# A change to a kernel

A Trainium2 kernel in Tile for eight cores. Each change is traced through the code before it is run; then its result is given, and at the end why.

## The inputs

From the reference program:

~~~python
kernel_name = 'mk_vit_tower_postln_d1_tok_img768_r4_ac5911'
~~~

The reference program's inputs, by name, type and shape, before any split over the cores:

~~~text
x: bfloat16 [32, 64, 64, 3]
L0_tok_W: bfloat16 [768, 192]
L0_tok_b: bfloat16 [192]
L0_tok_pos_emb: bfloat16 [16, 192]
L0_attn_Wq: bfloat16 [192, 192]
L0_attn_bq: bfloat16 [192]
L0_attn_Wk: bfloat16 [192, 192]
L0_attn_bk: bfloat16 [192]
L0_attn_Wv: bfloat16 [192, 192]
L0_attn_bv: bfloat16 [192]
L0_attn_Wout: bfloat16 [192, 192]
L0_attn_bout: bfloat16 [192]
L0_ffn_W1: bfloat16 [8, 192, 768]
L0_ffn_b1: bfloat16 [8, 768]
L0_ffn_W2: bfloat16 [8, 768, 192]
L0_ffn_b2: bfloat16 [8, 192]
L0_ffn_Wr: bfloat16 [192, 8]
L0_ffn_br: bfloat16 [8]
~~~

## The kernel

This version passes the check below.

~~~python
import numpy as np
import concourse.bass as bass
from concourse import mybir
BF = mybir.dt.bfloat16
F32 = mybir.dt.float32
AF = mybir.ActivationFunctionType
ALU = mybir.AluOpType
AX = mybir.AxisListType
ALLC = ("core_a", "core_b", "hbm")
GROUPS = [list(range(8))]
BANK = 2048
def input_shard_spec():
    return {
        "x": (None, ("core_a", "core_b"), "hbm", None),
        "L0_tok_pos_emb": (ALLC, None),
        "L0_ffn_W1": (ALLC, None, None),
        "L0_ffn_b1": (ALLC, None),
        "L0_ffn_W2": (ALLC, None, None),
    }
WARM = [18, 0, 6, 9, 0, 3, 3]
def _consts():
    c = np.zeros((128, 18), np.float32)
    p = np.arange(128)
    c[:, 0] = (p // 16) % 2 == 0
    c[:, 1] = (p // 16) % 2 == 1
    c[:, 2:18] = (p[:, None] % 16) == np.arange(16)[None, :]
    return c
def kernel(tc, ins, outs):
    nc = tc.nc
    ET = mybir.EngineType
    consts = nc.inline_tensor(_consts(), name="consts")
    with tc.sbuf_pool(name="sb", bufs=1) as sb, tc.psum_pool(name="ps", bufs=1) as ps:
        with tc.manual_schedule(engines={ET.PE, ET.Activation, ET.DVE, ET.Pool}):
            _emit(tc, nc, ins, outs, consts, sb, ps)
def _emit(tc, nc, ins, outs, consts, sb, ps):
    def S(name, shape, dt=BF):
        return sb.tile(shape, dt, name=name)
    def P(name, shape, bank, dt=F32):
        return ps.tile(shape, dt, name=name, offset=bank * BANK)
    cst = S("cst", [128, 18], F32)
    ident = S("ident", [128, 128])
    X = S("X", [128, 4, 2, 48])
    Wtok = S("Wtok", [99, 4, 2, 192])
    xT = S("xT", [99, 2, 4, 64])
    Wnat = [S(f"Wnat{i}", [96, 2, 192]) for i in range(4)]
    WT = [S(f"WT{i}", [97, 2, 192]) for i in range(4)]
    Wr = S("Wr", [128, 2, 8])
    brr = S("brr", [64, 8])
    W1a = S("W1a", [128, 768])
    W1b = S("W1b", [128, 768])
    b1p = S("b1p", [128, 768])
    ones = S("ones", [128, 512])
    W2 = S("W2", [128, 6, 192])
    b2r = S("b2r", [128, 192])
    names = ["L0_attn_Wk", "L0_attn_Wq", "L0_attn_Wv", "L0_attn_Wout"]
    bnames = ["L0_attn_bk", "L0_attn_bq", "L0_attn_bv", "L0_attn_bout"]
    def ldW(i):
        nc.sync.dma_start(out=Wnat[i][:], in_=ins[names[i]].rearrange("(t p) e -> p t e", p=96))
    nc.sync.dma_start(out=X[:].rearrange("p r w c -> p (r w c)"), in_=ins["x"].rearrange("i (g r) w c -> (i g) (r w c)", g=4))
    ldW(1)
    Wtd = ins["L0_tok_W"].rearrange("(g p r) e -> p g (r e)", g=4, r=2)
    for g in (0, 2):
        nc.sync.dma_start(out=Wtok[0:96, g : g + 2].rearrange("p g r e -> p g (r e)"), in_=Wtd[:, g : g + 2])
    ldW(0)
    nc.sync.dma_start(out=Wtok[96:98, 3, 1, :], in_=ins["L0_tok_pos_emb"][:, :])
    nc.sync.dma_start(out=Wtok[98:99, 3, 1, :], in_=ins["L0_tok_b"][:].unsqueeze(0))
    nc.sync.dma_start(out=cst[:], in_=consts[:, :])
    ldW(2)
    ldW(3)
    W1d = ins["L0_ffn_W1"][0]
    nc.sync.dma_start(out=W1a[:], in_=W1d[0:128, :])
    nc.sync.dma_start(out=W1b[0:64, :], in_=W1d[128:192, :])
    nc.sync.dma_start(out=W1b[64:128, :], in_=W1d[128:192, :])
    nc.sync.dma_start(out=W2[:], in_=ins["L0_ffn_W2"][0].rearrange("(p k) d -> p k d", k=6))
    nc.vector.memset(ident[:], 0.0)
    nc.vector.memset(xT[96:99, 1, 3, :], 1.0)
    nc.gpsimd.affine_select(
        out=ident[:], in_=ident[:], compare_op=ALU.not_equal, fill=1.0, base=0, pattern=[[-1, 128]], channel_multiplier=1
    )
    nc.gpsimd.tensor_copy(
        xT[96:98, 1, 3, :].rearrange("p (w i) -> p w i", w=2), ident[96:98, 96:98].unsqueeze(2).to_broadcast([2, 2, 32])
    )
    for i in (1, 0, 2, 3):
        nc.gpsimd.dma_start(out=WT[i][96:97, 1, :], in_=ins[bnames[i]][:].unsqueeze(0))
    nc.gpsimd.dma_start(out=Wr[:, 0, :], in_=ins["L0_ffn_Wr"][0:128, :])
    nc.gpsimd.dma_start(out=Wr[0:64, 1, :], in_=ins["L0_ffn_Wr"][128:192, :])
    nc.gpsimd.dma_start(out=brr[:], in_=ins["L0_ffn_br"][:].unsqueeze(0).to_broadcast([64, 8]))
    nc.gpsimd.memset(b1p[:], 0.0)
    nc.gpsimd.dma_start(out=b1p[0:1, :], in_=ins["L0_ffn_b1"][:, :])
    nc.gpsimd.dma_start(out=b2r[:], in_=ins["L0_ffn_b2"][:, :].unsqueeze(1).to_broadcast([8, 16, 192]))
    hT = S("hT", [97, 2, 64])
    attnT = S("attnT", [97, 2, 64])
    hsA = S("hsA", [128, 64])
    hsB = S("hsB", [128, 64])
    everyA = [S(f"everyA{h}", [128, 8, 32]) for h in range(2)]
    everyB = S("everyB", [128, 8, 64])
    Vx = S("Vx", [128, 6, 4, 17])
    Wx = S("Wx", [128, 480])
    econst = S("econst", [64, 8], F32)
    junk = S("junk", [128, 128])
    nc.vector.memset(junk[:], 0.0)
    dps = [P("dpa", [128, 128], 3), P("dpb", [128, 128], 1), P("dpc", [128, 128], 0)]
    def warm(n, w=0):
        for _ in range(n):
            nc.tensor.matmul(dps[w][:], junk[:], junk[:], start=True, stop=True)
    nc.vector.memset(hT[96:97, 1, :], 1.0)
    nc.vector.memset(attnT[96:97, 1, :], 1.0)
    nc.vector.memset(Vx[:], 0.0)
    for g in range(4):
        nc.vector.memset(Vx[32 * g : 32 * g + 32, :, g, 16], 1.0)
    nc.vector.memset(ones[:], 1.0)
    A = S("A", [128, 8, 16])
    nc.vector.memset(A[64:128], 0.0)
    epsc = S("epsc", [64, 1], F32)
    nc.vector.memset(epsc[:], 1e-5)
    maskS = cst[0:96, 0:2]
    maskD = cst[0:64, 2:18]
    nc.scalar.preload_act_table_set("exp_and_friends")
    warm(WARM[0])
    X2 = [S(f"X2{w}", [128, 192]) for w in range(2)]
    xps = [P(f"xps{r}", [96, 2, 128], r, BF) for r in range(2)]
    for w in range(2):
        nc.vector.tensor_copy(X2[w][:].rearrange("p (r c) -> p r c", r=4), X[:, :, w, :])
    for r in range(2):
        for w in range(2):
            nc.tensor.transpose(xps[r][:, w, :], X2[w][:, r::2], ident[:])
    for g in (0, 2):
        for r in range(2):
            src = xps[r][:].rearrange("p w (i g) -> p g w i", g=4)[:, g : g + 2]
            dst = xT[0:96, r, g : g + 2].rearrange("p g (w i) -> p g w i", w=2)
            if r == 1:
                nc.scalar.copy(dst, src)
            else:
                nc.vector.tensor_copy(dst, src)
    nc.vector.memset(Wx[:], 0.0)
    nc.vector.memset(econst[:], float(np.e))
    def wtrans(i, tiles):
        for ti in range(2):
            for to in range(2):
                nc.tensor.transpose(
                    tiles[ti][:, to * 96 : to * 96 + 96], Wnat[i][:, to, ti * 96 : ti * 96 + 96], ident[0:96, 0:96]
                )
    def kk(t):
        return 96 + t
    wq = P("wq", [96, 2, 192], 6, BF)
    wk = [P(f"wk{i}", [96, 192], 4 + i, BF) for i in range(2)]
    wv = P("wv", [96, 2, 192], 3, BF)
    wo = P("wo", [96, 2, 192], 4, BF)
    wtrans(1, [wq[:, 0], wq[:, 1]])
    nc.scalar.copy(WT[1][0:96], wq[:])
    warm(WARM[1])
    hps = [P("hps0", [96, 96], 2), P("hps1", [96, 96], 0)]
    xTf = xT[:].rearrange("p r g k -> p (r g k)")
    order = [(g, r) for gg in (0, 2) for r in (0, 1) for g in (gg, gg + 1)]
    def emb(t, i):
        g, r = order[i]
        n, cols = (99, 64) if i == 7 else (96, 96)
        off = (4 * r + g) * 64
        nc.tensor.matmul(
            hps[t][:, 0:cols],
            Wtok[0:n, g, r, t * 96 : t * 96 + 96],
            xTf[0:n, off : off + cols],
            start=i == 0,
            stop=i == 7,
        )
    for t in range(2):
        for i in range(7):
            emb(t, i)
    for t in range(2):
        emb(t, 7)
    nc.vector.tensor_copy(hT[0:96, 0, :], hps[0][:, 0:64])
    nc.scalar.copy(hT[0:96, 1, :], hps[1][:, 0:64])
    wtrans(0, wk)
    nc.scalar.copy(WT[0][0:96, 0], wk[0][:])
    nc.vector.tensor_copy(WT[0][0:96, 1], wk[1][:])
    kps = P("kps", [96, 2, 64], 0)
    qps = P("qps", [96, 2, 64], 1)
    qTm = S("qTm", [96, 2, 2, 64])
    kT = S("kT", [96, 2, 64])
    def proj(i, dst):
        for to in range(2):
            for t in range(2):
                nc.tensor.matmul(
                    dst[:, to, :], WT[i][0 : kk(t), t, to * 96 : to * 96 + 96], hT[0 : kk(t), t, :], start=t == 0, stop=t == 1
                )
    proj(1, qps)
    nc.vector.tensor_tensor(
        out=qTm[:],
        in0=qps[:].unsqueeze(1).to_broadcast([96, 2, 2, 64]),
        in1=maskS.unsqueeze(2).unsqueeze(3).to_broadcast([96, 2, 2, 64]),
        op=ALU.mult,
    )
    proj(0, kps)
    wtrans(2, [wv[:, 0], wv[:, 1]])
    nc.scalar.copy(kT[:], kps[:])
    nc.vector.tensor_copy(WT[2][0:96], wv[:])
    wtrans(3, [wo[:, 0], wo[:, 1]])
    nc.scalar.copy(WT[3][0:96], wo[:])
    def vproj():
        for hh in range(2):
            for t in range(2):
                nc.tensor.matmul(
                    vps[64 * hh : 64 * hh + 64, :],
                    hT[0 : kk(t), t, :],
                    WT[2][0 : kk(t), t, hh * 96 : hh * 96 + 96],
                    start=t == 0,
                    stop=t == 1,
                )
    vps = P("vps", [128, 96], 2)
    rps = P("rps", [64, 192], 3)
    def embN(lo, hi):
        for i in range(lo, hi):
            g, r = order[i]
            n = 99 if i == 7 else 96
            nc.tensor.matmul(rps[:], xT[0:n, r, g, :], Wtok[0:n, g, r, :], start=i == 0, stop=False)
    sps = P("sps", [128, 3, 512], 5)
    for hh in range(2):
        for w in range(2):
            g = 2 * hh + w
            for j in range(3):
                for p in range(2):
                    nc.tensor.matmul(
                        sps[32 * g : 32 * g + 32, j, 32 * p : 32 * p + 32],
                        qTm[32 * j : 32 * j + 32, p, hh, 32 * w : 32 * w + 32],
                        kT[32 * j : 32 * j + 32, hh, 32 * w : 32 * w + 32],
                        start=True,
                        stop=True,
                    )
    vproj()
    sview = sps[:, :, 0:64].rearrange("p j (s k) -> p j s k", s=2)
    smax = S("smax", [128, 3, 2], F32)
    nc.vector.tensor_reduce(out=smax[:], in_=sview, axis=AX.X, op=ALU.max)
    sd = S("sd", [128, 3, 2, 32], F32)
    nc.vector.tensor_tensor(out=sd[:], in0=sview, in1=smax[:].unsqueeze(3).to_broadcast([128, 3, 2, 32]), op=ALU.subtract)
    for g in range(4):
        nc.scalar.copy(Vx[32 * g : 32 * g + 32, :, g, 0:16], vps[32 * g : 32 * g + 32, :].rearrange("p (h d) -> p h d", d=16))
    E = S("E", [128, 192])
    nc.scalar.activation(E[:], sd[:].rearrange("p j s k -> p (j s k)"), AF.Exp, scale=0.25)
    nc.scalar.preload_act_table_set("sqrt_and_friends")
    embN(0, 8)
    warm(WARM[2], 1)
    PT = S("PT", [128, 192])
    nc.vector.transpose(PT[:], E[:])
    avp = P("avp", [96, 2, 4, 17], 0)
    for j in range(3):
        for s in range(2):
            h = 2 * j + s
            nc.tensor.matmul(avp[32 * j : 32 * j + 32, s, :, :], PT[:, 32 * h : 32 * h + 32], Vx[:, h, :, :], start=True, stop=True)
    warm(WARM[3], 1)
    rec = S("rec", [96, 2, 4], F32)
    nc.vector.reciprocal(rec[:], avp[:, :, :, 16])
    an = S("an", [96, 4, 2, 16])
    nc.vector.tensor_tensor(
        out=an[:].rearrange("p g s d -> p s g d"),
        in0=avp[:, :, :, 0:16],
        in1=rec[:].unsqueeze(3).to_broadcast([96, 2, 4, 16]),
        op=ALU.mult,
    )
    nc.vector.transpose(attnT[0:96].rearrange("p t k -> p (t k)"), an[:].rearrange("p g s d -> p (g s d)"))
    for t in range(2):
        nc.tensor.matmul(rps[:], attnT[0 : kk(t), t, :], WT[3][0 : kk(t), t, :], start=False, stop=t == 1)
    fps = [P(f"fps{k}", [128, 512], (4, 5, 6, 7, 2, 3)[k]) for k in range(6)]
    b1v = b1p[:].rearrange("d (p k) -> d k p", k=6)
    def bias(k):
        nc.tensor.matmul(fps[k][:], b1v[:, k, :], ones[:], start=True, stop=False)
    for k in range(5):
        bias(k)
    def ln_stats(src, cent, nm):
        st = S("st" + nm, [64, 6], F32)
        mv = S("mv" + nm, [64, 2], F32)
        nc.vector.bn_stats(st[:], src)
        nc.vector.bn_aggr(mv[:], st[:])
        nc.vector.tensor_scalar(out=cent, in0=src, scalar1=mv[:, 0:1], scalar2=None, op0=ALU.subtract)
        return mv
    def rstd_of(mv, nm):
        std = S("std" + nm, [64, 1], F32)
        rstd = S("rstd" + nm, [64, 1], F32)
        nc.scalar.activation(std[:], mv[:, 1:2], AF.Sqrt, bias=epsc[:])
        nc.vector.reciprocal(rstd[:], std[:])
        return rstd
    rc = S("rc", [64, 192])
    mv = ln_stats(rps[:], rc[:], "a")
    rstd = rstd_of(mv, "a")
    dg = S("dg", [64, 64])
    nc.vector.tensor_scalar(out=dg[:], in0=ident[0:64, 0:64], scalar1=rstd[:], scalar2=None, op0=ALU.mult)
    tpA = P("tpA", [128, 64], 1)
    tpB = P("tpB", [128, 64], 0)
    nc.tensor.matmul(tpA[:], rc[:, 0:128], dg[:], start=True, stop=True)
    nc.tensor.matmul(tpB[0:64, :], rc[:, 128:192], dg[:], start=True, stop=True)
    nc.tensor.matmul(tpB[64:128, :], rc[:, 128:192], dg[:], start=True, stop=True)
    nc.scalar.copy(hsA[:], tpA[:])
    nc.vector.tensor_copy(hsB[:], tpB[:])
    nc.scalar.preload_act_table_set("gelu_apprx_tanh_and_others")
    with tc.collective(
        replica_groups=GROUPS, shared_outs=[everyA[0][:], everyA[1][:], everyB[:]], sems=3, stream="x"
    ) as cc:
        for i, (e, h) in enumerate(((everyA[0], hsA[:, 0:32]), (everyA[1], hsA[:, 32:64]), (everyB, hsB[:]))):
            inc = cc.remote_dma_broadcast_einops(e[:], h, remote_sem=cc.sems[i], repeat="R p f -> S p R f")
        for i, e in enumerate((everyA[0], everyA[1], everyB)):
            cc.wait_inc(cc.sems[i], inc, acquire=[e[:]])
    bias(5)
    warm(WARM[5], 2)
    lps = P("lps", [64, 8], 1)
    nc.tensor.matmul(lps[:], hsA[:], Wr[:, 0, :], start=True, stop=False)
    nc.tensor.matmul(lps[:], hsB[0:64, :], Wr[0:64, 1, :], start=False, stop=True)
    warm(WARM[6], 2)
    lg = S("lg", [64, 8], F32)
    top = S("top", [64, 8], F32)
    ld = S("ld", [64, 8], F32)
    ee = S("ee", [64, 8], F32)
    esum = S("esum", [64, 1], F32)
    erec = S("erec", [64, 1], F32)
    gm = S("gm", [64, 8], F32)
    nc.vector.tensor_tensor(out=lg[:], in0=lps[:], in1=brr[:], op=ALU.add)
    nc.vector.max(top[:], lg[:])
    nc.vector.tensor_scalar(out=ld[:], in0=lg[:], scalar1=top[:, 0:1], scalar2=None, op0=ALU.subtract)
    nc.gpsimd.tensor_tensor(out=ee[:], in0=econst[:], in1=ld[:], op=ALU.pow)
    nc.vector.reduce_sum(esum[:], ee[:], axis=AX.X)
    nc.vector.reciprocal(erec[:], esum[:])
    nc.vector.scalar_tensor_tensor(out=gm[:], in0=lg[:], scalar=top[:, 1:2], in1=ee[:], op0=ALU.is_ge, op1=ALU.mult)
    nc.vector.scalar_tensor_tensor(
        out=A[0:64],
        in0=gm[:].unsqueeze(2).to_broadcast([64, 8, 16]),
        scalar=erec[:],
        in1=maskD.unsqueeze(1).to_broadcast([64, 8, 16]),
        op0=ALU.mult,
        op1=ALU.mult,
    )
    Wf = S("Wf", [128, 64])
    dgp = S("dgp", [64, 64])
    nc.vector.tensor_copy(
        dgp[:].rearrange("p (h w a) -> p w h a", h=2, w=2), dg[:].rearrange("p (w h a) -> p w h a", w=2, h=2)
    )
    hid = S("hid", [128, 6, 512])
    pieces = ((0, 1), (2,), (3,))
    ysb = [S(f"ysb{i}", [128, len(p), 192]) for i, p in enumerate(pieces)]
    z = [S(f"z{i}", [128, len(p), 192]) for i, p in enumerate(pieces)]
    where = {m: (i, p.index(m)) for i, p in enumerate(pieces) for m in p}
    yps = [P(f"yps{m}", [128, 192], (0, 1, 4, 5)[m]) for m in range(4)]
    W1av = W1a[:].rearrange("d (p k) -> d k p", k=6)
    W1bv = W1b[:].rearrange("d (p k) -> d k p", k=6)
    def passA(k, h):
        nc.tensor.matmul(
            fps[k][:].rearrange("p (s w i) -> p s w i", s=8, w=2)[:, :, h, :], W1av[:, k, :], everyA[h][:], start=False, stop=k >= 2 and h == 1
        )
    def passB(pr):
        for i in range(2):
            h = slice(64 * i, 64 * i + 64)
            nc.tensor.matmul(fps[2 * pr + i][:], W1bv[h, 2 * pr + i, :], everyB[h], start=False, stop=pr == 0)
    def gelu(k):
        nc.scalar.activation(
            hid[:, k, :].rearrange("p (m s a) -> p s m a", m=4, s=8),
            fps[k][:].rearrange("p (s m a) -> p s m a", s=8, m=4),
            AF.Gelu_apprx_tanh,
        )
    def ffn2(k, ms=range(4)):
        for m in ms:
            nc.tensor.matmul(yps[m][:], hid[:, k, m * 128 : m * 128 + 128], W2[:, k, :], start=k == 0, stop=k == 5)
    for h in range(2):
        for k in range(2):
            passA(k, h)
    passB(0)
    gelu(0)
    gelu(1)
    passB(1)
    passB(2)
    for k in (2, 3, 4):
        passA(k, 0)
        passA(k, 1)
        gelu(k)
    ffn2(0)
    passA(5, 0)
    passA(5, 1)
    gelu(5)
    ffn2(1)
    ffn2(2)
    wps2 = P("wps2", [128, 128], 6)
    nc.tensor.matmul(wps2[:, 0:64], A[:].rearrange("p r a -> p (r a)"), ident[:, 0:64], start=True, stop=True)
    nc.vector.tensor_copy(
        Wf[:].rearrange("p (h w a) -> p w h a", h=2, w=2), wps2[:, 0:64].rearrange("p (w h a) -> p w h a", w=2, h=2)
    )
    for lo, x, src in ((0, 240, wps2[:, 0:96]), (96, 48, wps2[:, 16:48])):
        nc.vector.tensor_copy(
            Wx[:, lo : lo + 2 * x].rearrange("p (m x) -> p m x", m=2)[:, :, 0:16],
            src.rearrange("p (m x) -> p m x", m=2)[:, :, 0:16],
        )
    for m in range(4):
        for k in (3, 4, 5):
            ffn2(k, [m])
        i, o = where[m]
        if m % 2 == 0:
            nc.vector.tensor_copy(ysb[i][:, o, :], yps[m][:])
        else:
            nc.scalar.copy(ysb[i][:, o, :], yps[m][:])
    nc.scalar.preload_act_table_set("sqrt_and_friends")
    cps = P("cps", [64, 192], 7)
    nc.tensor.matmul(cps[:], dgp[:], rc[:], start=True, stop=False)
    nc.tensor.matmul(cps[:], Wf[:], b2r[:], start=False, stop=False)
    with tc.collective(replica_groups=GROUPS, shared_outs=[t[:] for t in z], sems=len(pieces), stream="x") as cc:
        for i in range(len(pieces)):
            inc = cc.remote_dma_broadcast_einops(
                z[i][:], ysb[i][:], remote_sem=cc.sems[i], rearrange="R (S a) m c -> S (R a) m c"
            )
        for i in range(len(pieces)):
            cc.wait_inc(cc.sems[i], inc, acquire=[z[i][:]])
    for m in range(4):
        i, o = where[m]
        nc.tensor.matmul(cps[:], Wx[:, 64 * m : 64 * m + 64], z[i][:, o, :], start=False, stop=m == 3)
    cent = S("cent", [64, 192])
    mv2 = ln_stats(cps[:], cent[:], "b")
    rstd2 = rstd_of(mv2, "b")
    fin = S("fin", [64, 192])
    nc.vector.tensor_scalar(out=fin[:], in0=cent[:], scalar1=rstd2[:], scalar2=None, op0=ALU.mult)
    outr = [S(f"outr{h}", [16, 8, 2, 192]) for h in range(2)]
    with tc.collective(replica_groups=GROUPS, shared_outs=[outr[0][:], outr[1][:]], sems=2, stream="x") as cc:
        for h in range(2):
            inc = cc.remote_dma_broadcast_einops(
                outr[h][:], fin[32 * h : 32 * h + 32, :], remote_sem=cc.sems[h], repeat="R (w p) f -> S p R w f", sizes={"w": 2}
            )
        for h in range(2):
            cc.wait_inc(cc.sems[h], inc, acquire=[outr[h][:]])
    for h in range(2):
        nc.sync.dma_start(
            out=outs[0][16 * h : 16 * h + 16].rearrange("i n d -> i (n d)"), in_=outr[h][:].rearrange("p r w f -> p (r w f)")
        )
~~~

## The check

Each version is built for the chip and then run in the instruction-level simulator with its race detector on. The run must end, and the outputs must be finite and agree with the reference within bounds. A version can fail by a data race, a semaphore race, a deadlock, NaN or inf, wrong values, a read of memory that it has not written, or a refusal by the build. The simulator fills memory that was never written with NaN and refuses most reads of bytes that still belong to an earlier tile. Tile gives a tile its slot at its first write; tiles of one tag take their slots in the order in which the code first writes them, while other ready work may be reordered; a deadlock over slots is found when the kernel is built. The race detector takes semaphore waits and drains, with what follows from them, as order. Queue order serves between TensorE's matmuls and transposes, except in the row-tile case below; on another engine it does not order a compute instruction's write after an earlier compute instruction's read, whatever the distance. It also counts as data races, when nothing orders them, two engines on one PSUM bank and 32-partition quadrant, reads included; two matmuls from different row tiles of one tiling mode into one bank and quadrant; and two Pool instructions in which different Q7 cores both read or both write the same 16 partitions, the cores being counted from each operand's start partition. A wait on an engine's compute instruction covers its earlier compute instructions. Most reads of SBUF or PSUM bytes last written under another tensor's name are refused, padding included.

## Change 1, to the kernel above

~~~diff
--- before.py
+++ after.py
@@ -17,7 +17,7 @@
         "L0_ffn_b1": (ALLC, None),
         "L0_ffn_W2": (ALLC, None, None),
     }
-WARM = [18, 0, 6, 9, 0, 3, 3]
+WARM = [18, 0, 15, 9, 0, 3, 3]
 def _consts():
     c = np.zeros((128, 18), np.float32)
     p = np.arange(128)
@@ -25,6 +25,9 @@
     c[:, 1] = (p // 16) % 2 == 1
     c[:, 2:18] = (p[:, None] % 16) == np.arange(16)[None, :]
     return c
+def _bf16(v):
+    bits = np.array([v], np.float32).view(np.uint32) & np.uint32(0xFFFF0000)
+    return float(bits.view(np.float32)[0])
 def kernel(tc, ins, outs):
     nc = tc.nc
     ET = mybir.EngineType
@@ -42,7 +45,7 @@
     X = S("X", [128, 4, 2, 48])
     Wtok = S("Wtok", [99, 4, 2, 192])
     xT = S("xT", [99, 2, 4, 64])
-    Wnat = [S(f"Wnat{i}", [96, 2, 192]) for i in range(4)]
+    Wnat = [S(f"Wnat{i}", [96, 2, 193 if i == 3 else 192]) for i in range(4)]
     WT = [S(f"WT{i}", [97, 2, 192]) for i in range(4)]
     Wr = S("Wr", [128, 2, 8])
     brr = S("brr", [64, 8])
@@ -55,7 +58,7 @@
     names = ["L0_attn_Wk", "L0_attn_Wq", "L0_attn_Wv", "L0_attn_Wout"]
     bnames = ["L0_attn_bk", "L0_attn_bq", "L0_attn_bv", "L0_attn_bout"]
     def ldW(i):
-        nc.sync.dma_start(out=Wnat[i][:], in_=ins[names[i]].rearrange("(t p) e -> p t e", p=96))
+        nc.sync.dma_start(out=Wnat[i][:, :, 0:192], in_=ins[names[i]].rearrange("(t p) e -> p t e", p=96))
     nc.sync.dma_start(out=X[:].rearrange("p r w c -> p (r w c)"), in_=ins["x"].rearrange("i (g r) w c -> (i g) (r w c)", g=4))
     ldW(1)
     Wtd = ins["L0_tok_W"].rearrange("(g p r) e -> p g (r e)", g=4, r=2)
@@ -72,6 +75,7 @@
     nc.sync.dma_start(out=W1b[0:64, :], in_=W1d[128:192, :])
     nc.sync.dma_start(out=W1b[64:128, :], in_=W1d[128:192, :])
     nc.sync.dma_start(out=W2[:], in_=ins["L0_ffn_W2"][0].rearrange("(p k) d -> p k d", k=6))
+    C3 = S("C3", [96, 2, 192])
     nc.vector.memset(ident[:], 0.0)
     nc.vector.memset(xT[96:99, 1, 3, :], 1.0)
     nc.gpsimd.affine_select(
@@ -80,14 +84,8 @@
     nc.gpsimd.tensor_copy(
         xT[96:98, 1, 3, :].rearrange("p (w i) -> p w i", w=2), ident[96:98, 96:98].unsqueeze(2).to_broadcast([2, 2, 32])
     )
-    for i in (1, 0, 2, 3):
+    for i in (1, 0, 2):
         nc.gpsimd.dma_start(out=WT[i][96:97, 1, :], in_=ins[bnames[i]][:].unsqueeze(0))
-    nc.gpsimd.dma_start(out=Wr[:, 0, :], in_=ins["L0_ffn_Wr"][0:128, :])
-    nc.gpsimd.dma_start(out=Wr[0:64, 1, :], in_=ins["L0_ffn_Wr"][128:192, :])
-    nc.gpsimd.dma_start(out=brr[:], in_=ins["L0_ffn_br"][:].unsqueeze(0).to_broadcast([64, 8]))
-    nc.gpsimd.memset(b1p[:], 0.0)
-    nc.gpsimd.dma_start(out=b1p[0:1, :], in_=ins["L0_ffn_b1"][:, :])
-    nc.gpsimd.dma_start(out=b2r[:], in_=ins["L0_ffn_b2"][:, :].unsqueeze(1).to_broadcast([8, 16, 192]))
     hT = S("hT", [97, 2, 64])
     attnT = S("attnT", [97, 2, 64])
     hsA = S("hsA", [128, 64])
@@ -111,8 +109,26 @@
     nc.vector.memset(ones[:], 1.0)
     A = S("A", [128, 8, 16])
     nc.vector.memset(A[64:128], 0.0)
-    epsc = S("epsc", [64, 1], F32)
-    nc.vector.memset(epsc[:], 1e-5)
+    nc.vector.memset(C3[:], -1.0 / 64)
+    epsc = S("epsc", [128, 2])
+    nc.vector.memset(epsc[:], 0.0)
+    for col, left in enumerate((np.sqrt(192 * 9e-5), np.sqrt(192 * 1e-5))):
+        for row in (0, 32, 64):
+            part = _bf16(left)
+            nc.vector.memset(epsc[row : row + 1, col : col + 1], part)
+            left -= part
+    nc.gpsimd.affine_select(
+        out=C3[:], in_=C3[:], compare_op=ALU.not_equal, fill=191.0 / 64, base=0, pattern=[[96, 2], [-1, 192]], channel_multiplier=1
+    )
+    nc.gpsimd.dma_start(
+        out=Wnat[3][:, :, 192:193], in_=ins[bnames[3]].rearrange("(t p o) -> p t o", t=2, o=1), allow_slow_non_contiguous=True
+    )
+    nc.gpsimd.dma_start(out=Wr[:, 0, :], in_=ins["L0_ffn_Wr"][0:128, :])
+    nc.gpsimd.dma_start(out=Wr[0:64, 1, :], in_=ins["L0_ffn_Wr"][128:192, :])
+    nc.gpsimd.dma_start(out=brr[:], in_=ins["L0_ffn_br"][:].unsqueeze(0).to_broadcast([64, 8]))
+    nc.gpsimd.memset(b1p[:], 0.0)
+    nc.gpsimd.dma_start(out=b1p[0:1, :], in_=ins["L0_ffn_b1"][:, :])
+    nc.gpsimd.dma_start(out=b2r[:], in_=ins["L0_ffn_b2"][:, :].unsqueeze(1).to_broadcast([8, 16, 192]))
     maskS = cst[0:96, 0:2]
     maskD = cst[0:64, 2:18]
     nc.scalar.preload_act_table_set("exp_and_friends")
@@ -145,7 +161,7 @@
     wq = P("wq", [96, 2, 192], 6, BF)
     wk = [P(f"wk{i}", [96, 192], 4 + i, BF) for i in range(2)]
     wv = P("wv", [96, 2, 192], 3, BF)
-    wo = P("wo", [96, 2, 192], 4, BF)
+    wo = P("wo", [97, 2, 192], 4)
     wtrans(1, [wq[:, 0], wq[:, 1]])
     nc.scalar.copy(WT[1][0:96], wq[:])
     warm(WARM[1])
@@ -194,8 +210,12 @@
     wtrans(2, [wv[:, 0], wv[:, 1]])
     nc.scalar.copy(kT[:], kps[:])
     nc.vector.tensor_copy(WT[2][0:96], wv[:])
-    wtrans(3, [wo[:, 0], wo[:, 1]])
-    nc.scalar.copy(WT[3][0:96], wo[:])
+    for ti in range(2):
+        for to in range(2):
+            nc.tensor.matmul(
+                wo[:, ti, :], Wnat[3][:, to, ti * 96 : ti * 96 + 97], C3[:, to, :], start=to == 0, stop=to == 1
+            )
+    nc.scalar.copy(WT[3][:], wo[:])
     def vproj():
         for hh in range(2):
             for t in range(2):
@@ -207,12 +227,7 @@
                     stop=t == 1,
                 )
     vps = P("vps", [128, 96], 2)
-    rps = P("rps", [64, 192], 3)
-    def embN(lo, hi):
-        for i in range(lo, hi):
-            g, r = order[i]
-            n = 99 if i == 7 else 96
-            nc.tensor.matmul(rps[:], xT[0:n, r, g, :], Wtok[0:n, g, r, :], start=i == 0, stop=False)
+    rps = P("rps", [64, 193], 3)
     sps = P("sps", [128, 3, 512], 5)
     for hh in range(2):
         for w in range(2):
@@ -237,7 +252,9 @@
     E = S("E", [128, 192])
     nc.scalar.activation(E[:], sd[:].rearrange("p j s k -> p (j s k)"), AF.Exp, scale=0.25)
     nc.scalar.preload_act_table_set("sqrt_and_friends")
-    embN(0, 8)
+    for t in range(2):
+        nc.tensor.matmul(rps[:, 0:192], hT[0:96, t, :], C3[:, t, :], start=t == 0, stop=False)
+    nc.tensor.matmul(rps[:, 192:193], ones[:, 0:64], epsc[:, 0:1], start=False, stop=False)
     warm(WARM[2], 1)
     PT = S("PT", [128, 192])
     nc.vector.transpose(PT[:], E[:])
@@ -258,29 +275,25 @@
     )
     nc.vector.transpose(attnT[0:96].rearrange("p t k -> p (t k)"), an[:].rearrange("p g s d -> p (g s d)"))
     for t in range(2):
-        nc.tensor.matmul(rps[:], attnT[0 : kk(t), t, :], WT[3][0 : kk(t), t, :], start=False, stop=t == 1)
+        nc.tensor.matmul(rps[:, 0:192], attnT[0 : kk(t), t, :], WT[3][0 : kk(t), t, :], start=False, stop=t == 1)
     fps = [P(f"fps{k}", [128, 512], (4, 5, 6, 7, 2, 3)[k]) for k in range(6)]
     b1v = b1p[:].rearrange("d (p k) -> d k p", k=6)
     def bias(k):
         nc.tensor.matmul(fps[k][:], b1v[:, k, :], ones[:], start=True, stop=False)
     for k in range(5):
         bias(k)
-    def ln_stats(src, cent, nm):
-        st = S("st" + nm, [64, 6], F32)
-        mv = S("mv" + nm, [64, 2], F32)
-        nc.vector.bn_stats(st[:], src)
-        nc.vector.bn_aggr(mv[:], st[:])
-        nc.vector.tensor_scalar(out=cent, in0=src, scalar1=mv[:, 0:1], scalar2=None, op0=ALU.subtract)
-        return mv
-    def rstd_of(mv, nm):
+    def rstd_of(src, cent, nm):
+        sq = S("sq" + nm, [64, 193])
+        ss = S("ss" + nm, [64, 1], F32)
         std = S("std" + nm, [64, 1], F32)
         rstd = S("rstd" + nm, [64, 1], F32)
-        nc.scalar.activation(std[:], mv[:, 1:2], AF.Sqrt, bias=epsc[:])
+        nc.scalar.activation(sq[:], src, AF.Square, accum_out=ss[:])
+        nc.scalar.activation(std[:], ss[:], AF.Sqrt, scale=1.0 / 192)
+        nc.vector.tensor_copy(cent, src[:, 0:192])
         nc.vector.reciprocal(rstd[:], std[:])
         return rstd
     rc = S("rc", [64, 192])
-    mv = ln_stats(rps[:], rc[:], "a")
-    rstd = rstd_of(mv, "a")
+    rstd = rstd_of(rps[:], rc[:], "a")
     dg = S("dg", [64, 64])
     nc.vector.tensor_scalar(out=dg[:], in0=ident[0:64, 0:64], scalar1=rstd[:], scalar2=None, op0=ALU.mult)
     tpA = P("tpA", [128, 64], 1)
@@ -298,6 +311,10 @@
             inc = cc.remote_dma_broadcast_einops(e[:], h, remote_sem=cc.sems[i], repeat="R p f -> S p R f")
         for i, e in enumerate((everyA[0], everyA[1], everyB)):
             cc.wait_inc(cc.sems[i], inc, acquire=[e[:]])
+    w2m = S("w2m", [128, 7], F32)
+    W2c = S("W2c", [128, 6, 192])
+    b2c = S("b2c", [128, 192])
+    nc.vector.reduce_sum(w2m[:, 0:3], W2[:, 0:3], axis=AX.X)
     bias(5)
     warm(WARM[5], 2)
     lps = P("lps", [64, 8], 1)
@@ -315,6 +332,11 @@
     nc.vector.max(top[:], lg[:])
     nc.vector.tensor_scalar(out=ld[:], in0=lg[:], scalar1=top[:, 0:1], scalar2=None, op0=ALU.subtract)
     nc.gpsimd.tensor_tensor(out=ee[:], in0=econst[:], in1=ld[:], op=ALU.pow)
+    nc.vector.reduce_sum(w2m[:, 3:6], W2[:, 3:6], axis=AX.X)
+    nc.vector.reduce_sum(w2m[:, 6:7], b2r[:], axis=AX.X)
+    nc.vector.tensor_scalar(out=w2m[:], in0=w2m[:], scalar1=1.0 / 192, scalar2=None, op0=ALU.mult)
+    for k in range(6):
+        nc.vector.tensor_scalar(out=W2c[:, k, :], in0=W2[:, k, :], scalar1=w2m[:, k : k + 1], scalar2=None, op0=ALU.subtract)
     nc.vector.reduce_sum(esum[:], ee[:], axis=AX.X)
     nc.vector.reciprocal(erec[:], esum[:])
     nc.vector.scalar_tensor_tensor(out=gm[:], in0=lg[:], scalar=top[:, 1:2], in1=ee[:], op0=ALU.is_ge, op1=ALU.mult)
@@ -326,6 +348,7 @@
         op0=ALU.mult,
         op1=ALU.mult,
     )
+    nc.vector.tensor_scalar(out=b2c[:], in0=b2r[:], scalar1=w2m[:, 6:7], scalar2=None, op0=ALU.subtract)
     Wf = S("Wf", [128, 64])
     dgp = S("dgp", [64, 64])
     nc.vector.tensor_copy(
@@ -355,7 +378,7 @@
         )
     def ffn2(k, ms=range(4)):
         for m in ms:
-            nc.tensor.matmul(yps[m][:], hid[:, k, m * 128 : m * 128 + 128], W2[:, k, :], start=k == 0, stop=k == 5)
+            nc.tensor.matmul(yps[m][:], hid[:, k, m * 128 : m * 128 + 128], W2c[:, k, :], start=k == 0, stop=k == 5)
     for h in range(2):
         for k in range(2):
             passA(k, h)
@@ -393,9 +416,10 @@
         else:
             nc.scalar.copy(ysb[i][:, o, :], yps[m][:])
     nc.scalar.preload_act_table_set("sqrt_and_friends")
-    cps = P("cps", [64, 192], 7)
-    nc.tensor.matmul(cps[:], dgp[:], rc[:], start=True, stop=False)
-    nc.tensor.matmul(cps[:], Wf[:], b2r[:], start=False, stop=False)
+    cps = P("cps", [64, 193], 7)
+    nc.tensor.matmul(cps[:, 0:192], dgp[:], rc[:], start=True, stop=False)
+    nc.tensor.matmul(cps[:, 192:193], ones[:, 0:64], epsc[:, 1:2], start=False, stop=False)
+    nc.tensor.matmul(cps[:, 0:192], Wf[:], b2c[:], start=False, stop=False)
     with tc.collective(replica_groups=GROUPS, shared_outs=[t[:] for t in z], sems=len(pieces), stream="x") as cc:
         for i in range(len(pieces)):
             inc = cc.remote_dma_broadcast_einops(
@@ -405,10 +429,9 @@
             cc.wait_inc(cc.sems[i], inc, acquire=[z[i][:]])
     for m in range(4):
         i, o = where[m]
-        nc.tensor.matmul(cps[:], Wx[:, 64 * m : 64 * m + 64], z[i][:, o, :], start=False, stop=m == 3)
+        nc.tensor.matmul(cps[:, 0:192], Wx[:, 64 * m : 64 * m + 64], z[i][:, o, :], start=False, stop=m == 3)
     cent = S("cent", [64, 192])
-    mv2 = ln_stats(cps[:], cent[:], "b")
-    rstd2 = rstd_of(mv2, "b")
+    rstd2 = rstd_of(cps[:], cent[:], "b")
     fin = S("fin", [64, 192])
     nc.vector.tensor_scalar(out=fin[:], in0=cent[:], scalar1=rstd2[:], scalar2=None, op0=ALU.mult)
     outr = [S(f"outr{h}", [16, 8, 2, 192]) for h in range(2)]
~~~

### Trace

1. Hunks in order.
- `WARM[2]` 6 to 15: more dummy matmuls into `dps[1]`, bank 1.
- `_bf16` is a host helper.
- `Wnat[3]` grows to [96,2,193]; `ldW` writes columns 0:192.
- `C3` [96,2,192] is new.
- `WT[3]`'s bias DMA goes; the Pool DMAs and the `b1p` memset move later.
- `epsc` becomes bf16 [128,2]; `C3` gets a memset and an `affine_select`; a DMA fills `Wnat[3]` column 192.
- `wo` becomes fp32 [97,2,192] in bank 4, made by four matmuls.
- `rps` (bank 3) and `cps` (bank 7) become [64,193]; `embN` goes.
- `ln_stats` goes; `rstd_of` uses Square with `accum_out`, then Sqrt.
- `w2m`, `W2c`, `b2c` are new; `ffn2` and `cps` read the centred copies.

2. `C3` contents. The memset gives -1/64. The select evaluates p + 96t - e and fills 191/64 where it is 0. At p=0,t=0 that is e=0; at p=5,t=1, e=101; at p=95,t=1, e=191. So `C3` = 3(I - J/192) with row 96t+p. 191 needs eight significant bits, so both values are exact in bf16. DVE writes before Pool reads the same tile, a dependency that Tile turns into a semaphore.

3. Do the Q7 cores clash on the new select? It starts at partition 0 and covers 96, so cores 0 to 5 read and write their own 16 partitions. The earlier `tensor_copy` to `xT[96:98]` and from `ident[96:98]` has core 0 on partitions 96 and 97, outside 0 to 95. The `ident` select has the same core mapping as the new one. The `b1p` memset writes other bytes and still follows the `xT` copy. No pair overlaps. Pool now waits on DVE's memset, and the DVE instructions ahead of it are memsets that need nothing from Pool, so no cycle forms.

4. `Wnat[3]` bytes. The sync DMA writes [0:192] in both t blocks; the Pool DMA writes column 192 from a [192] bias seen as [96,2,1]. These are disjoint and complete. The destination keeps partitions in dim 0 and has no repeated element. Its single-element runs are slow, which the call's flag declares. Block 1 starts at byte 386, a multiple of 2, so bf16 alignment holds.

5. `wo`. For ti=0 the stationary columns are 0:97; for ti=1 they are 96:193, the last being 192, the final column. K=96, M=97, N=192. Row e of block ti is sum over o of W[o,96ti+e]·C3[o,:], the scaled centred transpose. Row 96 of block 1 is the centred bias; row 96 of block 0 is an ordinary weight column, and `WT[3][0:kk(0)]` stops at 96, so nobody reads it. Each block is 768 bytes, 1536 in all, one bank. The second `start` clears bits after the first group has finished. `nc.scalar.copy(WT[3][:], wo[:])` reads 97×2×192, all written as `wo`, and thereby fills row 96, which the removed DMA used to fill. The first `wo` matmul overlaps `wk0`'s bytes, so it waits for ACT's copy out of bank 4; the second block follows in PE order.

6. `rps`. `hT[0:96,t]` times `C3[:,t]` gives 3 times the centred embedding; `hT` already holds position and token bias through `emb`. Token order matches the old `xT[.., r, g, :]`, since `emb` streams the same columns. Attention adds 3 times its centred projection.

7. Column 192 is written with `start=False` only. Does it add to unwritten NaN, or to old data in bank 7? The Trainium skill's PSUM page states that a first matmul clears the bits of the whole 2 KiB bank in the quadrants it writes, and that a matmul without it overwrites where the bit is clear. `start=t == 0` on `rps[:, 0:192]` covers quadrants 0 and 1, and the column matmul also writes partitions 0:64. It overwrites. For `cps` the `dgp` matmul does the same before `epsc[:, 1:2]`. No later `start` falls in either bank before the read. The absent `stop` on that column changes nothing in the data.

8. Value of the column: `ones` is 1.0 on all 128 rows, `epsc` is zero but for rows 0, 32, 64, whose three truncated parts add to sqrt(192·9e-5), or sqrt(192·1e-5) in column 1. Memset starts 0, 32 and 64 are quadrant starts. Squared, this adds 192·9e-5 to the sum of squares; Sqrt with scale 1/192 gives 3·sqrt(var+1e-5), and `rc` holds 3 times the centred value, so the product is right. In `cps` no factor 3 remains, because `dg` carried 1/3; column 1 fits.

9. Is `rps` read by two engines at once? ACT reads `src` in Square, DVE reads `src[:, 0:192]` in `tensor_copy`: one bank, the same quadrants, a collision even as reads. The old code read it on DVE alone. Tile's bank tracker serializes any same-bank pair of two engines within a tensor, and both name one tile, so the copy waits for Square. The same holds for `cps`. `fps[5]` later writes bank 3 over `rps`'s bytes and so waits for both readers.

10. Row tiles. In `rps`, K is 96, 128, 96 and 97, all of the full-array mode. In `cps`, K=64 from `dgp` is followed by K=128 from `ones`; the old code already had K=64 then K=128 from `Wf`, and the rule names different row tiles of one mode, which these are not.

11. `rstd_of` operands. `sq` is bf16 [64,193] in SBUF and `ss` is fp32, so accumulation is not low precision. Sqrt reads `ss` after Square on ACT, a tile dependency with its semaphore. The skill's ScalarE page lists cheap functions as filler in every set and places a load where one is needed, so Square after the sqrt preload gives right values.

12. `w2m`. Columns 0:3, 3:6 and 6:7 are all written before the in-place scaling; output is fp32. `W2c[:, k]` subtracts each row's mean for k=0..5, and all six are written before `ffn2(0)`. `b2c` uses column 6 over 128 rows and is written before the `Wf` matmul. All inputs start at partition 0. LN1's output has zero mean, so the total is centred and dropping the mean subtraction is sound.

13. Precision. The residual now passes through bf16 `hT` instead of an fp32 second accumulation, and rounded `WT[3]` and `W2c` leave small means. Both are of bf16 size, like the roundings already in `rc` and `hsA`. A near tie in `is_ge` on the router could flip an expert; the printed lines cannot exclude it.

14. `warm(WARM[2], 1)` has 15 trips into bank 1 after `qps` was consumed; `tpA` follows on PE. Only the count changes.

15. Weighing: no certain fault was found. The riskiest new access is the pair of reads of `rps[:]` on ACT and DVE, closed by same-tensor bank serialization; next is the `start=False` column, closed by the bank-wide clear. What remains is routing sensitivity and unseen builder arguments. The forecast is a pass.

Verdict before the run: it passes the check (chance of passing: 81 in 100).

### Result

The version passed the check.

## Why change 1 passed

A near version read memory that it had not written, or went out of bounds:

~~~text
concourse.bass_interp.WorkerFailure: Worker process crashed during simulation: 1 (exit code 1), 2 (exit code 1), 3 (exit code 1), 4 (exit code 1), 5 (exit code 1), 6 (exit code 1), 8 (exit code 1)
Worker 1 raised RuntimeError: Attempt to read data for sbuf tensor C3_137 (id: 27) accessed memory that's uninitialized
(The other workers' errors are in this exception's `raised`, and on stderr.)
~~~

From that version to this one:

~~~diff
--- before.py
+++ after.py
@@ -87,16 +87,4 @@
     for i in (1, 0, 2):
         nc.gpsimd.dma_start(out=WT[i][96:97, 1, :], in_=ins[bnames[i]][:].unsqueeze(0))
-    nc.gpsimd.affine_select(
-        out=C3[:], in_=C3[:], compare_op=ALU.not_equal, fill=191.0 / 64, base=0, pattern=[[96, 2], [-1, 192]], channel_multiplier=1
-    )
-    nc.gpsimd.dma_start(
-        out=Wnat[3][:, :, 192:193], in_=ins[bnames[3]].rearrange("(t p o) -> p t o", t=2, o=1), allow_slow_non_contiguous=True
-    )
-    nc.gpsimd.dma_start(out=Wr[:, 0, :], in_=ins["L0_ffn_Wr"][0:128, :])
-    nc.gpsimd.dma_start(out=Wr[0:64, 1, :], in_=ins["L0_ffn_Wr"][128:192, :])
-    nc.gpsimd.dma_start(out=brr[:], in_=ins["L0_ffn_br"][:].unsqueeze(0).to_broadcast([64, 8]))
-    nc.gpsimd.memset(b1p[:], 0.0)
-    nc.gpsimd.dma_start(out=b1p[0:1, :], in_=ins["L0_ffn_b1"][:, :])
-    nc.gpsimd.dma_start(out=b2r[:], in_=ins["L0_ffn_b2"][:, :].unsqueeze(1).to_broadcast([8, 16, 192]))
     hT = S("hT", [97, 2, 64])
     attnT = S("attnT", [97, 2, 64])
@@ -130,4 +118,16 @@
             nc.vector.memset(epsc[row : row + 1, col : col + 1], part)
             left -= part
+    nc.gpsimd.affine_select(
+        out=C3[:], in_=C3[:], compare_op=ALU.not_equal, fill=191.0 / 64, base=0, pattern=[[96, 2], [-1, 192]], channel_multiplier=1
+    )
+    nc.gpsimd.dma_start(
+        out=Wnat[3][:, :, 192:193], in_=ins[bnames[3]].rearrange("(t p o) -> p t o", t=2, o=1), allow_slow_non_contiguous=True
+    )
+    nc.gpsimd.dma_start(out=Wr[:, 0, :], in_=ins["L0_ffn_Wr"][0:128, :])
+    nc.gpsimd.dma_start(out=Wr[0:64, 1, :], in_=ins["L0_ffn_Wr"][128:192, :])
+    nc.gpsimd.dma_start(out=brr[:], in_=ins["L0_ffn_br"][:].unsqueeze(0).to_broadcast([64, 8]))
+    nc.gpsimd.memset(b1p[:], 0.0)
+    nc.gpsimd.dma_start(out=b1p[0:1, :], in_=ins["L0_ffn_b1"][:, :])
+    nc.gpsimd.dma_start(out=b2r[:], in_=ins["L0_ffn_b2"][:, :].unsqueeze(1).to_broadcast([8, 16, 192]))
     maskS = cst[0:96, 0:2]
     maskD = cst[0:64, 2:18]
~~~

The change could most easily have broken at `C3`. Its `affine_select` has `in_=C3[:]`: it keeps the input wherever p + 96t - e is not 0 and puts 191/64 only on the diagonal, so nearly every element must already hold -1/64. What keeps it right is `nc.vector.memset(C3[:], -1.0 / 64)`, which stands above the select in this version. The memset covers all [96, 2, 192], and the dependency on the tile makes Pool wait for DVE.

The near version's message, "Attempt to read data for sbuf tensor C3_137 ... memory that's uninitialized", fits the moved block. There the select stood straight after the bias DMAs, ahead of the `epsc` loop and, as the moved lines place it, ahead of the memset. Tile derives dependencies from the order in which the code is written, so a memset written later is a write after the read and cannot feed it. The message names only the tensor, but the select must be the reader: the only other instructions that read `C3` are the `wo` and `rps` matmuls, and in both versions they stand after the memset and the select. The same block carried the Pool DMAs down with it, which needed no such move for their own data.

The rule, that a tile's bytes must be written in program order before an `affine_select`, or most other instructions, read them, comes from the message and the check.

On a chip. No chip run of this version is shown, and a pass in the simulator leaves that open.

The trace in hindsight. The forecast was right. Step 2 decided it: memset before select, with the order between DVE and Pool taken from the tile. Step 7 closed the `start=False` column by the bank-wide clear, and step 9 the two readers of `rps`.

Step 3's "No pair overlaps" is too wide. It holds for the new select, but the older `xT` copy has core 0 on partitions 96 and 97, which core 6 serves in the `ident` select and in the `b1p` memset. The copy's read of `ident` orders the first pair; for the second, writing other bytes does not clear it under the check's rule, which goes by partitions. The pass settles step 13's doubt about router ties for the test's inputs, and step 9's reliance on the bank tracker as far as the race detector goes. Steps 9 and 11 rested on Tile's ordering, not on printed waits.

To carry over. When a fill that reads its own output, such as an `affine_select` with `in_` equal to `out`, is added on one engine and its memset on another, check that the memset is written above it in the code.
